# A change to a kernel

A Trainium2 kernel in raw Bass. Each change is traced through the code before it is run; then its result is given, and at the end why.

## The inputs

From the reference program:

~~~python
kernel_name = 'mk_xattn_ffn_d2_seqx_r8_6f5bc6'
~~~

The reference program's inputs, by name, type and shape:

~~~text
x: float32 [4, 256, 256]
ctx_2048: float32 [4, 512, 256]
mask_BxS2_ik0: int32 [4, 512]
L0_xattn_Wq: float32 [256, 256]
L0_xattn_bq: float32 [256]
L0_xattn_Wk: float32 [256, 256]
L0_xattn_bk: float32 [256]
L0_xattn_Wv: float32 [256, 256]
L0_xattn_bv: float32 [256]
L0_xattn_Wo: float32 [256, 256]
L0_xattn_bo: float32 [256]
L0_xattn_ln_gamma: float32 [256]
L0_xattn_ln_beta: float32 [256]
L0_xattn_residual_scale: float32 []
L0_ffn_w_router: float32 [8, 256]
L0_ffn_wg: float32 [8, 640, 256]
L0_ffn_wu: float32 [8, 640, 256]
L0_ffn_wd: float32 [8, 256, 640]
L0_ffn_sg: float32 [2, 640, 256]
L0_ffn_su: float32 [2, 640, 256]
L0_ffn_sd: float32 [2, 256, 640]
L1_xattn_Wq: float32 [256, 256]
L1_xattn_bq: float32 [256]
L1_xattn_Wkv: float32 [256, 512]
L1_xattn_bkv: float32 [512]
L1_xattn_Wp: float32 [256, 256]
L1_xattn_bp: float32 [256]
L1_ffn_Wr: float32 [256, 8]
L1_ffn_Wg: float32 [8, 256, 176]
L1_ffn_Wu: float32 [8, 256, 176]
L1_ffn_Wd: float32 [8, 176, 256]
L1_ffn_Sg: float32 [256, 704]
L1_ffn_Su: float32 [256, 704]
L1_ffn_Sd: float32 [704, 256]
L1_ffn_Wsg: float32 [256, 1]
~~~

## The kernel

This version passes the check below. Parts that the changes do not touch are left out, as marked.

~~~python
import math
from contextlib import ExitStack
import concourse.bass as bass
from concourse import mybir
F32 = mybir.dt.float32
F32R = mybir.dt.float32r
BF16 = mybir.dt.bfloat16
F16 = mybir.dt.float16
I32 = mybir.dt.int32
ALU = mybir.AluOpType
ACT = mybir.ActivationFunctionType
AX = mybir.AxisListType
P = 128
BATCH, SEQ, KEYS, D = 4, 256, 512, 256
H, HD = 16, 16
NT = BATCH * SEQ // P
NK = BATCH * KEYS // P
KT = KEYS // P
QT = SEQ // P
C = D // P
ROW = 32
EPS = 1e-5
SHIFT = 1280.0
MAGIC = 1.5 * 2.0 ** 23
# ... lines 25 to 35 left out
        self.ring, self.ahead, self.before, self.after = ring, ahead, before, after
        self.reach, self.last = ring // steps, NE + before + after - 1
# ... lines 38 to 47 left out
ROWS = {n: i * D for i, n in enumerate(("bv0", "bo0", "gamma", "beta", "bq1", "bk1", "bv1", "bp1"))}
def warm_up(pe, bank, lhs, rhs, matmuls=10):
    for _ in range(matmuls):
        pe.matmul(bank, lhs, rhs, start=True, stop=True)
# ... lines 52 to 55 left out
        self.eng, self.sh = eng, sh
    def __call__(self, ins):
        self.each((ins,))
    def each(self, instructions):
        for ins in instructions:
            self.sh.dve_steps += 1
            ins.then_inc(self.sh.dve_step, 1)
        self.eng.wait_ge(self.sh.dve_step, self.sh.dve_steps)
def transpose_split_pe(pe, sh, turn, source, banks, halves=(0, 1)):
    for half in halves:
# ... lines 66 to 71 left out
def transpose_split_act(act, sh, turn, banks, halves=(0, 1)):
    for half in halves:
# ... lines 74 to 78 left out
def transpose_split_dve(dve, sh, turn, banks, halves=(0, 1)):
    for half in halves:
# ... lines 81 to 85 left out
def three_pass(pe, out, lhs, rhs, start, stop, check=True):
    last = None
    for c in range(C):
        (l_hi, l_lo), (r_hi, r_lo) = lhs(c), rhs(c)
        for n, (a, b) in enumerate(((l_hi, r_hi), (l_hi, r_lo), (l_lo, r_hi))):
            last = pe.matmul(out, a, b, start=start and c == 0 and n == 0, stop=stop and c == C - 1 and n == 2,
                             skip_group_check=not check)
    return last
def weight(sh, name, c, lo=0, hi=None):
    at, cols = WEIGHTS[name]
    layer, at = (1, at - CUT) if at >= CUT else (0, at)
    a = at + c * cols + lo
    b = at + c * cols + (cols if hi is None else hi)
    return sh.w_hi[layer][:, a:b], sh.w_lo[layer][:, a:b]
# ... lines 100 to 116 left out
        def sb(name, shape, dt=F32):
            return ctx.enter_context(nc.sbuf_tensor(f"{name}_{tag}", shape, dt))
        self.sh, self.layer, self.experts = sh, layer, experts
        self.heads_turn, self.turn = (1, 2) if layer == 0 else (4, 5)
# ... lines 121 to 129 left out
        sh = self.sh
# ... lines 131 to 172 left out
        sh, at = self.sh, ROWS["beta" if self.layer == 0 else "bp1"]
# ... lines 174 to 176 left out
        own, at = slice(2 * pair, 2 * pair + 2), ROWS["gamma"]
# ... lines 178 to 182 left out
        tiles, own = range(half * NT // 2, (half + 1) * NT // 2), self.own(half)
# ... lines 184 to 187 left out
        own = self.own(half)
# ... lines 189 to 196 left out
        sh, delta = self.sh, self.delta
# ... lines 198 to 209 left out
        for half in range(2):
# ... lines 211 to 223 left out
        def sb(name, shape, dt=F32):
            return ctx.enter_context(nc.sbuf_tensor(f"{name}_{tag}", shape, dt))
        self.sh, self.router, self.experts = sh, router, experts
        self.turn, self.layer = (2, 0) if router == "r0" else (5, 1)
# ... lines 228 to 242 left out
        sh, cols = self.sh, slice(half * 512, (half + 1) * 512)
# ... lines 244 to 249 left out
        sh, wide = self.sh, self.wide
        logits_moved, logits_turned = sh.router[1:3]
        for half in range(2):
# ... lines 253 to 258 left out
        sh, rank, chosen = self.sh, self.rank, self.chosen
# ... lines 260 to 287 left out
        sh, router, layer, experts = self.sh, self.router, self.layer, self.experts
# ... lines 289 to 322 left out
        sh, experts, picks, parts, sums = self.sh, self.experts, self.picks, self.parts, self.sums
# ... lines 324 to 357 left out
def attention0_block(nc, sh, dram, sem):
    W = QT * P
# ... lines 360 to 362 left out
    flat_parts = {"flat_q": nc.dram_tensor("flat_q_halves", (2, 2, P, W), F32, kind="Internal").ap(),
                  "flat_k": nc.dram_tensor("flat_k_halves", (2, 2, P, KEYS), F32, kind="Internal").ap()}
    with ExitStack() as ctx:
        def sb(name, shape, dt=F32):
            return ctx.enter_context(nc.sbuf_tensor(name, shape, dt))
# ... lines 368 to 374 left out
        ctx_raw = sb("ctx_raw", [P, C, KEYS])
        ctx_hi, ctx_lo = sb("ctx_hi", [P, C, KEYS], F32R), sb("ctx_lo", [P, C, KEYS], F32R)
        flat_q = [sb(f"flat_q{i}", [P, W], F32R) for i in range(2)]
        flat_k = [sb(f"flat_k{i}", [P, KEYS], F32R) for i in range(2)]
        queries = [sb(f"queries{i}", [P, H // 2, W], F32R) for i in range(2)]
# ... lines 380 to 385 stand in the diff
        score = [ctx.enter_context(nc.psum_tensor(f"score0_{i}", [P, 4, W], F32)) for i in range(2)]
        out = [ctx.enter_context(nc.psum_tensor(f"out0_{i}", [P, 512], F32)) for i in range(2)]
        xt_banks = [score[n // 2][:, n % 2 * 2:n % 2 * 2 + 2, :].rearrange("p a n -> p (a n)") for n in range(4)]
        ctx_in, ctx_hi_done, ctx_split, clip_turn = sem("ctx_in"), sem("ctx_hi_done"), sem("ctx_split"), sem("clip_turn")
# ... lines 390 to 395 left out
        with nc.Block() as block:
            @block.sync
            def _(sp):
                sp.dma_start(sh.x[:, :, :], dram["x"]).then_inc(x_in, 16)
                sp.dma_start(weights_raw[:, 0:CUT], dram["weights"][:, 0:CUT]).then_inc(w0_in, 16)
                sp.dma_start(ctx_raw[:, :, :], dram["ctx"][0]).then_inc(ctx_in, 16)
                sp.dma_start(sh.rows[:, :], dram["rows"].to_broadcast([P, len(ROWS) * D])).then_inc(rows_in, 16)
                sp.dma_start(weights_raw[:, CUT:], dram["weights"][:, CUT:]).then_inc(w1_in, 16)
                def to_slots(n, half, turn):
# ... lines 405 to 413 left out
                    for slot in range(SLOTS):
                        for i in range(2):
                            rows = slice(slot * ROW + i * HD, slot * ROW + (i + 1) * HD)
                            sp.dma_start(queries[half][rows, i::2, :].bitcast(F32), flat_parts["flat_q"][half, slot // 2].rearrange(
                                "(k i d) n -> i d k n", i=2, d=HD)[i]).then_inc(slots_in[half], 16)
                    sp.wait_ge(flat_out[1], 32 * n + 32)
                    for slot in range(SLOTS):
                        rows = slice(slot * ROW, (slot + 1) * ROW)
                        sp.dma_start(keys[half][rows, :, :].bitcast(F32), flat_parts["flat_k"][half, slot % 2].rearrange(
                            "(k r) n -> r k n", r=ROW)).then_inc(slots_in[half], 16)
                def load_ctx(batch):
                    sp.wait_ge(ctx_split, batch)
                    sp.dma_start(ctx_raw[:, :, :], dram["ctx"][batch % BATCH]).then_inc(ctx_in, 16)
                sp.wait_ge(zeroed, 2)
# ... lines 428 to 433 stand in the diff
                    to_slots(2 * b + 3, 1, b + 1)
                to_slots(2 * BATCH - 2, 0, BATCH - 1)
# ... lines 436 to 438 left out
                sp.wait_ge(ctx_in, 16 * BATCH)
            @block.gpsimd
            def _(pool):
                pool.memset(sh.ident[:, :], 0.0).then_inc(pool_set, 1)
# ... lines 443 to 445 left out
                for i in range(2):
                    pool.memset(queries[i][:, :, :].bitcast(F32), 0.0).then_inc(zeroed, 1)
# ... lines 448 to 630 left out
            def _(dve):
# ... lines 632 to 637 left out
                def take_values(pair, count):
                    dve.wait_ge(v_done, count)
                    bias = sh.rows[:, ROWS["bv0"]:ROWS["bv0"] + D].rearrange("p (h d) -> p h d", h=H)
# ... lines 641 to 644 left out
                def finish(group, batch, quad):
                    dve.wait_ge(turn_done, group + 3)
                    turned = proj[1][:, 0:QT * P].rearrange("p (t h d) -> p t h d", t=QT, h=4)
# ... lines 648 to 677 left out
                for i in range(2):
                    dve.memset(values[:, 2 * i:2 * i + 2, :, HD:HD + 1], 1.0).then_inc(init, 1)
                dve.wait_ge(init, 5)
                dve.sem_inc(exp_done, 2)
                dve.sem_inc(pv_done, 2)
                dve.sem_inc(turn_free, 1)
# ... lines 684 to 688 left out
                dve.tensor_scalar(sh.exp_max[:, :, 0], mask_f[:, :], EXP_CLIP, EXP_FLOOR, ALU.mult,
                                  ALU.add).then_inc(mask_set, 1)
                dve.memset(sh.exp_min[:, :], EXP_FLOOR).then_inc(mask_set, 1)
                dve.wait_ge(rows_in, 16)
                take_values(0, 1)
# ... lines 694 to 699 stand in the diff
                        if more and g % 2:
                            low(2 * b + g // 2 + 2, g // 2)
                        if more and g == 3:
                            take_values(0, 2 * b + 3)
                        if g == 0:
                            take_values(1, 2 * b + 2)
                            if more:
                                dve.wait_ge(ctx_in, 16 * b + 32)
                                split(b + 1)
                        batch = b if g else (b + BATCH - 1) % BATCH
# ... lines 710 to 716 left out
class Experts:
    def __init__(self, nc, ctx, sem, ffn):
        w, S, tag = ffn.width, ffn.ring, ffn.name
        def sb(n, shape, dt=F32):
            return ctx.enter_context(nc.sbuf_tensor(f"{n}_{tag}", shape, dt))
# ... lines 722 to 724 left out
        self.hi = [sb(f"weights_hi{k}", [P, self.gu_cols + D], F32R) for k in range(S)]
        self.lo = [sb(f"weights_lo{k}", [P, self.gu_cols + D], F32R) for k in range(S)]
# ... lines 727 to 748 left out
def experts_block(nc, sh, dram, sem, own, tag_n, router, out=None, ctx_early=None):
    ffn = own.ffn
    w, K, S, L, tag = ffn.width, ffn.steps, ffn.ring, ffn.ahead, ffn.name
    HALF = NT * P // 2
    TH = NT // 2
# ... lines 754 to 762 left out
    with ExitStack() as ctx:
        def sb(n, shape, dt=F32):
            return ctx.enter_context(nc.sbuf_tensor(f"{n}_{tag}", shape, dt))
        raw, hi, lo = own.raw, own.hi, own.lo
# ... lines 767 to 776 left out
        gate = [ctx.enter_context(nc.psum_tensor(f"gate{i}_{tag}", [P, 512], F32)) for i in range(2)]
        up = [ctx.enter_context(nc.psum_tensor(f"up{i}_{tag}", [P, 512], F32)) for i in range(2)]
# ... lines 779 to 781 left out
        first = routing.layer == 0
        blank = rows_out[0][:, :, :].rearrange("p s d -> p (s d)")
        blank_set, rows_blank = (sem("blank_set"), sem("rows_blank")) if first else (None, None)
        pair, turn_bank, row_y = (gate[0], up[0], gate[1]), up[1], (y[2], y[3], y[0])
# ... lines 786 to 800 left out
        def nth(step, it=0):
# ... lines 802 to 1144 left out
                    mix(3)
                    dve.wait_ge(mixed, 8 * TQ)
def keys_queries1_block(nc, sh, dram, sem):
# ... lines 1148 to 1155 stand in the diff
            return ctx.enter_context(nc.sbuf_tensor(f"{n}_k1", shape, dt))
        ctx_hi, ctx_lo = sb("ctx_hi", [P, C, KEYS], F32R), sb("ctx_lo", [P, C, KEYS], F32R)
        ctx_raw = [sh.heads[:, b * NT // 2:(b + 1) * NT // 2, :].rearrange("p t d -> p (t d)").rearrange(
            "p (c n) -> p c n", c=C) for b in range(2)]
        room = sh.q_stack[:, :, :].rearrange("p a n -> p (a n)").bitcast(F32).rearrange("p (i n) -> p i n", i=4)
        keys, scaled, parts = (room[:, i, :].rearrange("p (h d) -> p h d", d=HD) for i in range(1, 4))
        stage, stage_int = sh.q_stage[:, 0:KH, :, :], sh.q_stage[:, KH:2 * KH, :, :]
# ... lines 1163 to 1193 stand in the diff
            def _(pool):
                def thrice(tile):
                    return tile[:, :].unsqueeze(2).to_broadcast([P, KH, 3])
                def inverse_parts(batch):
                    pool.wait_ge(inverse_ready, batch + 1)
                    pool.wait_ge(turned, batch * 2 * TB + 1)
                    pool.tensor_copy(stage_int[:, :, 3, 0:3], thrice(inverse)).then_inc(parts_set, 1)
                    pool.wait_ge(parts_set, 4 * batch + 5)
                    pool.tensor_tensor(rest[:, :], inverse[:, :], stage_int[:, :, 3, 0], ALU.subtract).then_inc(parts_set, 1)
                    pool.wait_ge(parts_set, 4 * batch + 6)
                    pool.tensor_copy(stage_int[:, :, 3, 3:6], thrice(rest)).then_inc(parts_set, 1)
                    pool.wait_ge(parts_set, 4 * batch + 7)
                    pool.tensor_tensor(stage_int[:, :, 3, 6:9], thrice(rest), stage_int[:, :, 3, 3:6],
                                       ALU.subtract).then_inc(parts_set, 1)
                pool.sem_inc(parts_set, 4)
# ... lines 1209 to 1211 left out
                for batch in range(1, BATCH):
                    pool.wait_ge(ctx_in, 16 * batch + 16)
# ... lines 1214 to 1220 stand in the diff
                        pool.memset(sh.v_int[:, :, :, HD:], 0.0).then_inc(stage_set, 1)
                    inverse_parts(batch - 1)
                inverse_parts(BATCH - 1)
                pool.wait_ge(stage_done, BATCH)
                pool.wait_ge(ints_staged, BATCH + 1)
                pool.memset(q_ints[:, :, 3, :], 0.0).then_inc(stage_set, 1)
                pool.wait_ge(v_most_ready, 1)
                pool.partition_all_reduce(sh.v_scale[:, :], sh.v_inverse[:, :], P, bass.bass_isa.ReduceOp.max).then_inc(
                    v_scale_step, 1)
                pool.wait_ge(v_scale_step, 1)
                pool.tensor_scalar(sh.v_scale[:, :], sh.v_scale[:, :], 1.0 / 127.0, 1e-8, ALU.mult,
                                   ALU.max).then_inc(v_scale_step, 1)
                pool.wait_ge(turned, TURNS + 1)
                pool.memset(sh.q_stage[:, :, 3, :], 0.0).then_inc(stage_set, 1)
                pool.wait_ge(stage_set, 5)
                pool.wait_ge(v_scale_step, 2)
            @block.tensor
            def _(pe):
                pe.sem_inc(kv_done, 1)
# ... lines 1240 to 1261 stand in the diff
                        add_bias(kv[:, t // 2, (t % 2) * D:(t % 2 + 1) * D], 0, D, t % 2 == 0)
                    for t in range(NT):
                        cols, out = slice(t * P, (t + 1) * P), kv[:, t // 2, (t % 2) * D:(t % 2 + 1) * D]
                        last = three_pass(pe, out, lambda c: (sh.xt_hi[:, c, cols], sh.xt_lo[:, c, cols]),
                                          lambda c: weight(sh, "q1", c), start=False, stop=True, check=False)
                        if t % 4 == 3:
                            last.then_inc(q_done, 1)
                def turn_keys(b):
                    pe.wait_ge(sh.lo_ready, 4 * 2 * C)
                    pe.wait_ge(stage_done, b + 1)
                    pe.wait_ge(ints_staged, b + 2)
                    pe.wait_ge(parts_set, 4 * b + 8)
                    for n in range(2 * TB):
                        pe.wait_ge(stacked, b * 2 * TB + n + 1)
# ... lines 1276 to 1286 stand in the diff
                    turn_keys(b)
# ... lines 1288 to 1299 stand in the diff
            @block.scalar
            def _(act):
# ... lines 1302 to 1319 stand in the diff
                    act.activation(stage_int[:, :, 0:3, :], scaled[:, :, :].unsqueeze(2).to_broadcast([P, KH, 3, HD]),
                                   ACT.Copy).then_inc(ints_staged, 1)
                    for n in range(2 * TB):
# ... lines 1323 to 1336 stand in the diff
                    return tile[:, :].unsqueeze(2).to_broadcast([P, KH, HD])
                def by_tile(tile):
                    return tile.rearrange("p (k h) d -> p k h d", k=KT)
                step = Chain(dve, sh)
                dve.sem_inc(ints_staged, 1)
# ... lines 1342 to 1354 stand in the diff
                        nonlocal n
                        n += 1
                        ins.then_inc(dve_step, 1)
                        dve.wait_ge(dve_step, b * STEPS + n)
                    dve.wait_ge(ints_staged, b + 1)
                    for half in range(2):
                        own = slice(half * KT // 2, (half + 1) * KT // 2)
                        dve.wait_ge(kv_done, b * KT + half * KT // 2 + KT // 2 + 1)
# ... lines 1363 to 1365 left out
                    dve.wait_ge(parts_set, 4 * b + 4)
                    key_step(dve.reciprocal(inverse[:, :], scale[:, :]))
                    dve.sem_inc(inverse_ready, 1)
                    dve.tensor_tensor(by_tile(scaled), kv_keys, by_tile(over(inverse)), ALU.mult).then_inc(kv_read, 1)
                    own = values[:, b * KT:(b + 1) * KT, :] if isinstance(b, int) else values[:, bass.ds(b * KT, KT), :]
                    dve.tensor_copy(own, kv[:, :, D:2 * D]).then_inc(kv_read, 1)
                    dve.wait_ge(kv_read, 2 * b + 4)
                    key_step(dve.tensor_scalar(scaled[:, :, :], scaled[:, :, :], MAGIC, -MAGIC, ALU.add, ALU.add))
                    dve.sem_inc(ints_ready, 1)
                    own = sh.k_scale[:, b * KT:(b + 1) * KT, :] if isinstance(b, int) else sh.k_scale[:, bass.ds(b * KT, KT), :]
                    key_step(dve.tensor_copy(own, scale[:, :].rearrange("p (k h) -> p k h", k=KT)))
                    key_step(dve.tensor_tensor(keys[:, :, :], scaled[:, :, :], over(scale), ALU.mult))
                    dve.wait_ge(turned, b * 2 * TB + 1)
                    key_step(dve.tensor_copy(stage[:, :, 0, :], keys[:, :, :]))
# ... lines 1380 to 1418 stand in the diff
    CHUNKS = NK
    UNITS = HALF * NK * P // 512
    STEPS = GROUPS * CHUNKS
    AHEAD = CHUNKS + 5
    QW = HALF * P
    EXPS, ROUNDED, SCORES = 4, 6, 3
    TURN_AT, OUT_AT, TAKE_AT = 14, 6, 1
    with ExitStack() as ctx:
        def sb(n, shape, dt=F32):
            return ctx.enter_context(nc.sbuf_tensor(f"{n}_a1", shape, dt))
        exps = [sh.exps[:, i, :, :] for i in range(EXPS)]
        rounded = [sb(f"rounded{i}", [P, 2, QW], F16) for i in range(ROUNDED - 2)]
        rounded += [sh.rows[:, i * QW:(i + 1) * QW].bitcast(F16).rearrange("p (h q) -> p h q", h=2) for i in range(2)]
        q_now = [sb(f"q_now{i}", [P, QW], BF16) for i in range(2)]
        most = [sb(f"most{i}", [P, HALF, 2, UNITS // HALF]) for i in range(2)]
# ... lines 1434 to 1439 left out
        look = [ctx.enter_context(nc.psum_tensor(f"look{i}", [P, 2, 512], F32)) for i in range(2)]
        score = [ctx.enter_context(nc.psum_tensor(f"score1_{i}", [P, 512], F32)) for i in range(SCORES)]
        out = ctx.enter_context(nc.psum_tensor("out1", [P, 512], F32))
        look_done, look_read, top_done, shift_set = (sem(f"{n}_a1") for n in ("look_done", "look_read", "top_done", "shift_set"))
        score_done, exp_done, round_done = sem("score_done_a1"), sem("exp_done_a1"), sem("round_done")
# ... lines 1445 to 1450 stand in the diff
            group, c = step // CHUNKS, step % CHUNKS
            if step + AHEAD < GROUPS * UNITS:
                if c == OUT_AT + 1 and group:
                    same_bank.add(len(fills))
# ... lines 1455 to 1460 left out
        place, bank_of, freed, last_in, now = {}, {}, {}, {}, 1
        for at, fill in enumerate(fills):
            now = now if at in same_bank else 1 - now
# ... lines 1464 to 1467 left out
        with nc.Block() as block:
            @block.tensor
            def _(pe):
                def look_scores(n, heads):
# ... lines 1472 to 1475 left out
                    for h in heads:
                        rows = slice(64 * h, 64 * h + 64)
                        last = pe.matmul(look[bank_of[fill]][:, h, :], sh.q_stack[rows, t * PAIRS + p, :],
# ... lines 1479 to 1484 stand in the diff
                    pe.wait_ge(shift_set, 6 * group + 6)
                    bank = look[bank_of[fill]][:, 0, 0:QW // 2].bitcast(BF16)
                    for t in range(HALF):
                        row = (half * HALF + t) * H + 2 * p
# ... lines 1489 to 1502 left out
                def scores(step, h):
# ... lines 1504 to 1508 left out
                    rows = slice(64 * h, 64 * h + 64)
                    pe.matmul(score[n % SCORES][:, :], sh.ki_stack[rows, group % PAIRS, c * P:(c + 1) * P],
                              q_now[group % 2][rows, :], start=True, stop=True).then_inc(score_done, 1)
                def sums(first, part):
# ... lines 1513 to 1516 left out
                    for i in range(2):
                        for h in range(2):
                            rows = slice((2 * i + h) * ROW, (2 * i + h + 1) * ROW)
# ... lines 1520 to 1523 left out
                def weigh(first):
                    group, c = first // CHUNKS, first % CHUNKS
                    pe.wait_ge(round_done, first + 2)
                    for shifted in (True, False) if c % 8 == 6 else (True,):
                        for i in range(2):
                            for h in range(2):
                                rows, head = slice((2 * i + h) * ROW, (2 * i + h + 1) * ROW), 2 * (group % PAIRS) + h
                                if not shifted:
                                    rows = slice(rows.start, rows.start + HD)
                                last = pe.matmul(out[rows, :],
                                                 sh.v_int[:, c + i, head, :] if shifted else v_sums[:, c // 8, i, head, :],
                                                 rounded[(first + i) % ROUNDED][:, h, :] if shifted else back[:, :],
                                                 start=False, stop=c == CHUNKS - 2 and not shifted, skip_group_check=True)
# ... lines 1537 to 1547 stand in the diff
                    if step < STEPS:
                        scores(step, 0)
                    if ahead:
                        look_scores(step + AHEAD, (1, 0))
                    if step < STEPS:
# ... lines 1553 to 1570 left out
            def _(pool):
                def set_shift(group):
                    p, half = pair_half(group)
                    rows = slice(half * HALF, (half + 1) * HALF)
                    stage = sh.q_stage[:, :, :, :].rearrange("p (t h) a d -> p t h a d", h=H)[
                        :, rows, 2 * p:2 * p + 2, 3, 0:9].rearrange("p t h (a b) -> p t h b a", b=3)
                    scale = sh.q_scale_neg[:, :, 0].rearrange("p (t h) -> p t h", h=H)[:, rows, 2 * p:2 * p + 2]
# ... lines 1578 to 1622 left out
                for step in range(STEPS):
# ... lines 1624 to 1626 left out
                    pool.tensor_scalar(rounded[step % ROUNDED][:, :, :], exps[step % EXPS][:, :, :], 1.0,
                                       -SHIFT if step // 2 % 2 else SHIFT, ALU.mult, ALU.add).then_inc(round_done, 1)
# ... lines 1629 to 1635 left out
            def _(act):
                act.wait_ge(init, 5)
                for i in range(KT):
                    own = sh.v_int[:, i * BATCH:(i + 1) * BATCH, :, 0:HD]
                    act.wait_ge(v_scaled, i + 1)
                    act.activation(own, sh.values[:, i * BATCH:(i + 1) * BATCH, :].rearrange(
# ... lines 1642 to 1647 stand in the diff
                    if step < STEPS:
                        if step >= EXPS:
                            act.wait_ge(sums_done, 2 * ((step - EXPS) // 2) + 2)
                            act.wait_ge(round_done, step - EXPS + 1)
                        for h in range(2):
                            act.wait_ge(score_done, 2 * step + h + 1)
                            act.activation(exps[step % EXPS][:, h, :], score[(2 * step + h) % SCORES][:, :], ACT.Exp,
                                           scale=sh.k_scale[:, c, 2 * (group % PAIRS) + h:2 * (group % PAIRS) + h + 1]
                                           ).then_inc(exp_done, 1)
                    if c == TAKE_AT and group >= 1:
# ... lines 1658 to 1660 left out
                        act.activation(taken[:, :], out[:, :], ACT.Copy).then_inc(out_taken, 1)
            @block.vector
            def _(dve):
# ... lines 1664 to 1681 left out
                def finish(group):
                    (p, half), at = pair_half(group), place["out", group]
                    got = look[bank_of["out", group]][:, 0, 0:2 * ROW * HALF].rearrange("p (t h d) -> p t h d", t=HALF, h=2)
# ... lines 1685 to 1706 left out
def build_program(nc, dram, out):
    with ExitStack() as ctx:
        def sb(name, shape, dt=F32):
            return ctx.enter_context(nc.sbuf_tensor(name, shape, dt))
        def sem(name):
            return ctx.enter_context(nc.semaphore(name))
        sh = Shared()
        sh.dve_step, sh.dve_steps = sem("dve_step"), 0
        sh.std_asked, sh.std_ready, sh.xn_ready, sh.turned, sh.hi_ready, sh.lo_ready = (
            sem(n) for n in ("std_asked", "std_ready", "xn_ready", "xn_turned", "hi_ready", "lo_ready"))
# ... lines 1717 to 1723 stand in the diff
        w1_hi, w1_lo = sb("w1_hi", [P, WCOLS - CUT], F32R), sb("w1_lo", [P, WCOLS - CUT], F32R)
        sh.xt_hi, sh.xt_lo = sb("xt_hi", [P, C, NT * P], F32R), sb("xt_lo", [P, C, NT * P], F32R)
        sh.rows, sh.rs, sh.rs_bo = sb("rows", [P, len(ROWS) * D]), sb("rs", [P, 1]), sb("rs_bo", [P, D])
        sh.bias_q0, sh.bias_k0 = sb("bias_q0", [P, C]), sb("bias_k0", [P, C])
        sh.exp_max, sh.exp_min = sb("exp_max", [P, NK, 1]), sb("exp_min", [P, 1])
        sh.ident, sh.ident_bf, sh.ident_half = sb("ident", [P, P]), sb("ident_bf", [P, P], BF16), sb("ident_half", [P, P], F16)
        sh.priority = sb("priority", [P, NE])
        sh.before_me, sh.all_ones = sb("before_me", [P, P], BF16), sb("all_ones", [P, P], BF16)
        sh.tile_no = sb("tile_no", [P, TILES])
        sh.rows_in = nc.dram_tensor("expert_rows_in", (TILES + 3, TILE // P, P, D), F32, kind="Internal").ap()
        sh.rows_out = nc.dram_tensor("expert_rows_out", (TILES + 1, TILE // P, P, D), F32, kind="Internal").ap()
# ... lines 1735 to 1741 left out
        with ExitStack() as second:
            def sb2(name, shape, dt=F32):
                return second.enter_context(nc.sbuf_tensor(name, shape, dt))
# ... lines 1745 to 1792 left out
def kernel(**inputs):
# ... lines 1794 to 1802 left out
    dram["flat_k"] = nc.dram_tensor("flat_k_parts", (2, P, KEYS), F32, kind="Internal").ap()
# ... lines 1804 to 1807 left out
~~~

## The check

Each version is built for the chip and then run in the instruction-level simulator with its race detector on. The run must end, and the outputs must be finite and agree with the reference within bounds. A version can fail by a data race, a semaphore race, a deadlock, NaN or inf, wrong values, a read of memory that it has not written, or a refusal by the build. The simulator fills memory that was never written with NaN and refuses most reads of bytes that still belong to an earlier tile.

## Change 1, to the kernel above

~~~diff
--- before.py
+++ after.py
@@ -380,6 +380,7 @@
         keys = [sb(f"keys{i}", [P, H // 4, KEYS], F32R) for i in range(2)]
         values = sb("values", [P, KT, H, ROW])
         exp_max_now = sb("exp_max_now", [P, KT])
+        bias_hi, bias_lo = sb("bias_hi", [1, 3 * D], F32R), sb("bias_lo", [1, 3 * D], F32R)
         probs = [sb(f"probs{i}", [P, 4, W]) for i in range(KT)]
         outs, recip = sb("outs0", [P, W]), sb("recip0", [P, QT, 4])
         proj = [ctx.enter_context(nc.psum_tensor(f"proj{i}", [P, 512], F32)) for i in range(2)]
@@ -428,6 +429,9 @@
                 to_slots(0, 0, None)
                 load_ctx(1)
                 to_slots(1, 1, None)
+                sp.wait_ge(sh.bias_moved, 2)
+                for i, part in enumerate((bias_hi, bias_lo)):
+                    sp.dma_start(sh.bias_rows[i:i + 1, :], part[:, :].bitcast(F32)).then_inc(sh.bias_moved, 16)
                 with sp.Fori(0, BATCH - 2) as b:
                     to_slots(2 * b + 2, 0, b + 1)
                     load_ctx(b + 2)
@@ -694,6 +698,10 @@
                 step(dve.tensor_scalar(sh.rs[:, :], sh.rs[:, :], 0.0, 0.3, ALU.max, ALU.min))
                 step(dve.tensor_scalar(sh.rs_bo[:, :], sh.rows[:, ROWS["bo0"]:ROWS["bo0"] + D], sh.rs[:, 0:1],
                                        None, ALU.mult))
+                bias = sh.rows[0:1, ROWS["bq1"]:ROWS["bq1"] + 3 * D]
+                dve.tensor_copy(bias_hi[:, :], bias).then_inc(sh.bias_moved, 1)
+                dve.wait_ge(sh.bias_moved, 1)
+                dve.tensor_tensor(bias_lo[:, :], bias, bias_hi[:, :].bitcast(F32), ALU.subtract).then_inc(sh.bias_moved, 1)
                 def batch_steps(b, more):
                     for g in range(QUADS):
                         group, par = QUADS * b + g, g % 2
@@ -1148,8 +1156,9 @@
     KH = KT * H
     TH = NT * H
     TB = H // 4
-    STEPS = 11
+    STEPS = 13
     TURNS = BATCH * 2 * TB
+    BANKS = 4
     QTURNS = TH // 16
     with ExitStack() as ctx:
         def sb(n, shape, dt=F32):
@@ -1163,31 +1172,36 @@
         scale, inverse, rest = sb("scale", [P, KH]), sb("inverse", [P, KH]), sb("rest", [P, KH])
         values = sh.values
         ones, bias_parts = sb("ones", [2, P], F32R), sb("bias_parts", [2, 3 * D], F32R)
-        bias = sh.rows[0:2, ROWS["bq1"]:ROWS["bq1"] + 3 * D]
-        queries = sh.heads[:, :, :].rearrange("p t (h d) -> p (t h) d", h=H)
+        most_now = sh.rows[:, 0:D]
+        heads_halves = [sh.heads[:, i * NT // 2:(i + 1) * NT // 2, :].rearrange("p t (h d) -> p (t h) d", h=H)
+                        for i in range(2)]
+        rounded = heads_halves
+        queries = sh.rows[:, 0:4 * D].rearrange("p (i d) -> p i d", d=HD), heads_halves[0]
         q_inverse = sb("q_inverse", [P, TH])
         q_ints = sh.q_stack[:, :, :].rearrange("p a (h x d) -> p (a h) x d", h=2, x=4)
         stats, aggr = sb("stats", [P, NT, 6]), sb("aggr", [P, NT, 2])
         rstd, xn, minus_mean = sb("rstd", [P, NT]), sh.values[:, NK - NT:NK, :], sb("minus_mean", [P, NT])
         kv = ctx.enter_context(nc.psum_tensor("kv", [P, KT, 2 * D], F32))
-        turn = [ctx.enter_context(nc.psum_tensor(f"turn{i}_k1", [P, 8 * P], BF16)) for i in range(2)]
-        xt_banks = [ctx.enter_context(nc.psum_tensor(f"xt_bank{n}_k1", [P, 512], F32)) for n in range(2)]
-        xt_banks += [tile[:, :].bitcast(F32) for tile in turn]
+        turn = [ctx.enter_context(nc.psum_tensor(f"turn{i}_k1", [P, 8 * P], BF16)) for i in range(BANKS)]
+        xt_banks = [tile[:, :].bitcast(F32) for tile in turn]
         kv_keys = kv[:, :, 0:D].rearrange("p k (h d) -> p k h d", d=HD)
         q_bank = kv[:, :, :].rearrange("p k (h d) -> p (k h) d", d=HD)
         ctx_in, ctx_hi_done, ctx_split = sh.ctx_in, sem("ctx_hi_k1"), sem("ctx_split_k1")
         kv_done, kv_read, dve_step = sem("kv_done"), sem("kv_read"), sem("dve_step_k1")
         ints_ready, ints_staged, stage_set = sem("ints_ready_k1"), sem("ints_staged_k1"), sem("stage_set")
         stage_done, turned, stacked = sem("stage_done_k1"), sem("turned_k1"), sem("stacked_k1")
-        inverse_ready, parts_set, bias_set, mean_ready = (
-            sem("inverse_ready"), sem("parts_set"), sem("bias_set"), sh.mean_ready)
-        q_done, q_read, staged, v_most_ready, v_scale_step = (
-            sem(n) for n in ("q_done", "q_read", "staged_q1", "v_most_ready", "v_scale_step"))
+        inverse_ready, parts_set, bias_moved, mean_ready = (
+            sem("inverse_ready"), sem("parts_set"), sh.bias_moved, sh.mean_ready)
+        q_done, q_rounded, staged, v_most_ready, v_scale_step = (
+            sem(n) for n in ("q_done", "q_rounded", "staged_q1", "v_most_ready", "v_scale_step"))
+        sh.query_turns = turned, stacked, q_ints, TURNS
         with nc.Block() as block:
             @block.sync
             def _(sp):
+                sp.wait_ge(bias_moved, 34)
+                sp.dma_start(bias_parts[:, :].bitcast(F32), sh.bias_rows).then_inc(bias_moved, 16)
                 for b in range(2, BATCH):
-                    sp.wait_ge(ctx_split, b - 1)
+                    sp.wait_ge(ctx_split, b)
                     sp.wait_ge(ctx_in, 16 * b)
                     sp.dma_start(ctx_raw[b % 2], dram["ctx"][b]).then_inc(ctx_in, 16)
             @block.gpsimd
@@ -1214,7 +1228,7 @@
                     pool.wait_ge(kv_done, KT * batch + 1)
                     pool.tensor_scalar(ctx_hi[:, :, :], ctx_raw[batch % 2], 1.0, 0.0, ALU.mult,
                                        ALU.add).then_inc(ctx_hi_done, 1)
-                    pool.wait_ge(ctx_hi_done, batch + C)
+                    pool.wait_ge(ctx_hi_done, batch + C + 1)
                     pool.tensor_tensor(ctx_lo[:, :, :], ctx_raw[batch % 2], ctx_hi[:, :, :].bitcast(F32),
                                        ALU.subtract).then_inc(ctx_split, 1)
                     if batch == 1:
@@ -1240,22 +1254,30 @@
                 pe.sem_inc(turned, 1)
                 def add_bias(out, lo, hi, start=True, stop=False):
                     return pe.matmul(out, ones[:, :], bias_parts[:, lo:hi], start=start, stop=stop, skip_group_check=True)
+                def project_first():
+                    pe.wait_ge(kv_read, 2)
+                    for c in range(C):
+                        pe.wait_ge(ctx_split, c + 1)
+                        hi, lo = weight(sh, "kv1", c)
+                        for kt in range(KT):
+                            rows = slice(kt * P, (kt + 1) * P)
+                            for n, (a, b) in enumerate(((ctx_hi, hi), (ctx_hi, lo), (ctx_lo, hi))):
+                                pe.matmul(kv[:, kt, :], a[:, c, rows], b, start=c == 0 and n == 0, stop=False,
+                                          skip_group_check=True)
+                            if c == C - 1:
+                                if kt == 0:
+                                    pe.wait_ge(ctx_hi_done, C + 1)
+                                    pe.wait_ge(bias_moved, 50)
+                                add_bias(kv[:, kt, :], D, 3 * D, start=False, stop=True).then_inc(kv_done, 1)
                 def project(batch):
-                    first = isinstance(batch, int)
-                    pe.wait_ge(ctx_split, batch + 1)
+                    pe.wait_ge(ctx_split, batch + 2)
                     pe.wait_ge(kv_read, 2 * batch + 2)
-                    if not first:
-                        for kt in range(KT):
-                            add_bias(kv[:, kt, :], D, 3 * D)
+                    for kt in range(KT):
+                        add_bias(kv[:, kt, :], D, 3 * D)
                     for kt in range(KT):
                         rows = slice(kt * P, (kt + 1) * P)
-                        last = three_pass(pe, kv[:, kt, :], lambda c: (ctx_hi[:, c, rows], ctx_lo[:, c, rows]),
-                                          lambda c: weight(sh, "kv1", c), start=first, stop=not first, check=False)
-                        if first and kt == 0:
-                            pe.wait_ge(bias_set, 4)
-                        if first:
-                            last = add_bias(kv[:, kt, :], D, 3 * D, start=False, stop=True)
-                        last.then_inc(kv_done, 1)
+                        three_pass(pe, kv[:, kt, :], lambda c: (ctx_hi[:, c, rows], ctx_lo[:, c, rows]),
+                                   lambda c: weight(sh, "kv1", c), start=False, stop=True, check=False).then_inc(kv_done, 1)
                 def project_queries():
                     pe.wait_ge(kv_read, 2 * BATCH + 2)
                     for t in range(NT):
@@ -1276,11 +1298,12 @@
                         for j in range(2 * KT):
                             hp, kt = 2 * (n % TB) + j // KT, j % KT
                             at = kt * H + 2 * hp
-                            last = pe.transpose(turn[n % 2][:, j * P:(j + 1) * P],
+                            last = pe.transpose(turn[n % BANKS][:, j * P:(j + 1) * P],
                                                 (stage, stage_int)[n // TB][:, at:at + 2, :, :].rearrange("p h a d -> p (h a d)"),
                                                 sh.ident_bf[:, :])
                         last.then_inc(turned, 1)
-                project(0)
+                warm_up(pe, xt_banks[3], sh.w_hi[1][:, 0:P], sh.w_hi[1][:, 0:2 * D], 6)
+                project_first()
                 transpose_split_pe(pe, sh, 3, xn, xt_banks)
                 with pe.Fori(0, BATCH - 1) as b:
                     project(b + 1)
@@ -1288,12 +1311,12 @@
                 project_queries()
                 turn_keys(BATCH - 1)
                 pe.wait_ge(stage_set, 4)
-                for n in range(QTURNS):
-                    pe.wait_ge(staged, n // (QTURNS // 2) + 1)
+                pe.wait_ge(staged, 1)
+                for n in range(QTURNS // 2):
                     pe.wait_ge(stacked, TURNS + n + 1)
                     for j in range(8):
                         pair = 8 * n + j
-                        last = pe.transpose(turn[n % 2][:, j * P:(j + 1) * P],
+                        last = pe.transpose(turn[n % BANKS][:, j * P:(j + 1) * P],
                                             q_ints[:, 2 * pair:2 * pair + 2, :, :].rearrange("p h a d -> p (h a d)"),
                                             sh.ident_bf[:, :])
                     last.then_inc(turned, 1)
@@ -1302,18 +1325,14 @@
                 act.wait_ge(ctx_in, 16)
                 for c in range(C):
                     act.activation(ctx_hi[:, c, :], ctx_raw[0][:, c, :], ACT.Copy).then_inc(ctx_hi_done, 1)
-                act.activation(ones[:, :], sh.ident[0:2, :], ACT.Copy, bias=1.0, scale=0.0).then_inc(bias_set, 1)
-                act.activation(bias_parts[:, :], bias, ACT.Copy).then_inc(bias_set, 1)
+                act.activation(ones[:, :], sh.ident[0:2, :], ACT.Copy, bias=1.0, scale=0.0).then_inc(ctx_hi_done, 1)
                 norm_act(act, sh, 5, rstd)
                 act.wait_ge(mean_ready, 5)
                 for t in range(NT):
                     act.activation(xn[:, t, :], sh.x[:, t, :], ACT.Identity, scale=rstd[:, t:t + 1],
                                    bias=minus_mean[:, t:t + 1]).then_inc(sh.xn_ready, 1)
-                    if t == 0:
-                        act.wait_ge(bias_set, 3)
-                        act.activation(bias_parts[0:1, :], bias[0:1, :], ACT.Copy).then_inc(bias_set, 1)
                 transpose_split_act(act, sh, 3, xt_banks)
-                act.sem_inc(stacked, 2)
+                act.sem_inc(stacked, BANKS)
                 with act.Fori(0, BATCH) as b:
                     act.wait_ge(ints_ready, b + 1)
                     act.wait_ge(turned, b * 2 * TB + 1)
@@ -1323,14 +1342,20 @@
                         act.wait_ge(turned, b * 2 * TB + n + 2)
                         pair = 2 * (n % TB)
                         act.activation((sh.k_stack, sh.ki_stack)[n // TB][:, pair:pair + 2, bass.ds(b * KEYS, KEYS)],
-                                       turn[n % 2][:, :].rearrange("p (h k) -> p h k", h=2),
+                                       turn[n % BANKS][:, :].rearrange("p (h k) -> p h k", h=2),
                                        ACT.Copy).then_inc(stacked, 1)
-                act.wait_ge(ctx_split, BATCH)
-                for n in range(QTURNS):
-                    act.wait_ge(turned, TURNS + n + 2)
-                    act.activation(sh.q_stack[:, 8 * n:8 * n + 8, :], turn[n % 2][:, :].rearrange("p (h k) -> p h k", h=8),
-                                   ACT.Copy).then_inc(stacked, 1)
-                act.wait_ge(stacked, 2 + TURNS + QTURNS)
+                for half in range(2):
+                    act.wait_ge(q_rounded, half + 1)
+                    act.activation(q_ints[:, half * TH // 2:(half + 1) * TH // 2, 0:3, :],
+                                   rounded[half].unsqueeze(2).to_broadcast([P, TH // 2, 3, HD]), ACT.Copy).then_inc(staged, 1)
+                    if half == 0:
+                        for n in range(QTURNS // 2):
+                            act.wait_ge(turned, TURNS + n + 2)
+                            act.activation(sh.q_stack[:, 8 * n:8 * n + 8, :],
+                                           turn[n % BANKS][:, :].rearrange("p (h k) -> p h k", h=8),
+                                           ACT.Copy).then_inc(stacked, 1)
+                act.wait_ge(staged, 2)
+                act.wait_ge(stacked, BANKS + TURNS + QTURNS // 2)
             @block.vector
             def _(dve):
                 def over(tile):
@@ -1342,13 +1367,11 @@
                 dve.sem_inc(kv_read, 2)
                 for c in range(C):
                     dve.wait_ge(ctx_hi_done, c + 1)
-                    last = dve.tensor_tensor(ctx_lo[:, c, :], ctx_raw[0][:, c, :], ctx_hi[:, c, :].bitcast(F32), ALU.subtract)
-                last.then_inc(ctx_split, 1)
+                    dve.tensor_tensor(ctx_lo[:, c, :], ctx_raw[0][:, c, :], ctx_hi[:, c, :].bitcast(F32),
+                                      ALU.subtract).then_inc(ctx_split, 1)
                 norm_dve(dve, step, sh, 5, sh.x, stats, aggr, rstd)
                 dve.scalar_tensor_tensor(out=minus_mean[:, :], in0=aggr[:, :, 0], scalar=-1.0, in1=rstd[:, :],
                                          op0=ALU.mult, op1=ALU.mult).then_inc(mean_ready, 1)
-                dve.wait_ge(bias_set, 2)
-                dve.tensor_tensor(bias_parts[:, :], bias, bias_parts[:, :].bitcast(F32), ALU.subtract).then_inc(bias_set, 1)
                 def make_keys(b):
                     n = 0
                     def key_step(ins):
@@ -1380,39 +1403,56 @@
                     key_step(dve.tensor_tensor(parts[:, :, :], keys[:, :, :], stage[:, :, 0, :], ALU.subtract))
                     key_step(dve.tensor_copy(stage[:, :, 1, :], parts[:, :, :]))
                     key_step(dve.tensor_tensor(stage[:, :, 2, :], parts[:, :, :], stage[:, :, 1, :], ALU.subtract))
+                    dve.sem_inc(stage_done, 1)
+                    own = values[:, b * KT:(b + 1) * KT, :] if isinstance(b, int) else values[:, bass.ds(b * KT, KT), :]
+                    most = sh.v_inverse[:, :] if isinstance(b, int) else most_now
+                    key_step(dve.tensor_reduce(most, own.rearrange("p k j -> p j k"), AX.X, ALU.max,
+                                               apply_absolute_value=True))
+                    key_step(dve.tensor_tensor(sh.v_inverse[:, :], sh.v_inverse[:, :], most, ALU.max))
                     assert n == STEPS
-                    dve.sem_inc(stage_done, 1)
                 make_keys(0)
                 transpose_split_dve(dve, sh, 3, xt_banks)
                 with dve.Fori(1, BATCH) as b:
                     make_keys(b)
-                dve.tensor_reduce(sh.v_inverse[:, :], values[:, :, :].rearrange("p k j -> p j k"), AX.X, ALU.max,
-                                  apply_absolute_value=True).then_inc(v_most_ready, 1)
+                dve.sem_inc(v_most_ready, 1)
                 dve.wait_ge(ints_staged, BATCH + 1)
-                dve.wait_ge(ctx_split, BATCH)
-                for half in range(2):
+                dve.wait_ge(ctx_split, BATCH + 1)
+                def half_of(half):
                     own = slice(half * TH // 2, (half + 1) * TH // 2)
-                    got, q_scale = q_bank[:, own, :], sh.q_scale[:, own, 0]
+                    return own, sh.q_scale[:, own, 0]
+                def round_queries(half):
+                    own, q_scale = half_of(half)
+                    got, now = q_bank[:, own, :], rounded[half]
                     dve.wait_ge(q_done, half + 1)
                     step(dve.tensor_reduce(q_scale, got, AX.X, ALU.max, apply_absolute_value=True))
                     step(dve.tensor_scalar(q_scale, q_scale, HD ** -0.5 / 127.0, 1e-8, ALU.mult, ALU.max))
                     step(dve.reciprocal(q_inverse[:, own], q_scale))
                     step(dve.tensor_scalar(q_inverse[:, own], q_inverse[:, own], HD ** -0.5, None, ALU.mult))
-                    now, parts_now = queries[:, own, :], sh.q_stage[:, own, :, :]
                     step(dve.tensor_tensor(now, got, q_inverse[:, own].unsqueeze(2).to_broadcast([P, TH // 2, HD]), ALU.mult))
-                    step.each(dve.tensor_scalar(q_ints[:, own, part, :], now, MAGIC, -MAGIC, ALU.add, ALU.add)
-                              for part in range(3))
-                    dve.sem_inc(staged, 1)
                     step(dve.tensor_scalar(now, now, MAGIC, -MAGIC, ALU.add, ALU.add))
-                    step(dve.tensor_tensor(now, now, q_scale.unsqueeze(2).to_broadcast([P, TH // 2, HD]), ALU.mult))
-                    dve.wait_ge(turned, TURNS + 1)
+                    dve.sem_inc(q_rounded, 1)
+                def scale_queries(half):
+                    own, q_scale = half_of(half)
+                    step(dve.tensor_tensor(queries[half], rounded[half],
+                                           q_scale.unsqueeze(2).to_broadcast([P, TH // 2, HD]), ALU.mult))
+                def split_queries(half):
+                    own, now = half_of(half)[0], queries[half]
+                    parts_now = sh.q_stage[:, own, :, :]
                     step(dve.tensor_copy(parts_now[:, :, 0, :], now))
                     step(dve.tensor_tensor(now, now, parts_now[:, :, 0, :], ALU.subtract))
                     step(dve.tensor_copy(parts_now[:, :, 1, :], now))
                     step(dve.tensor_tensor(parts_now[:, :, 2, :], now, parts_now[:, :, 1, :], ALU.subtract))
+                round_queries(0)
+                scale_queries(0)
+                round_queries(1)
+                dve.wait_ge(turned, TURNS + 1)
+                split_queries(0)
+                dve.wait_ge(staged, 1)
+                scale_queries(1)
                 step(dve.tensor_scalar(sh.q_scale_neg[:, :, 0], sh.q_scale[:, :, 0], -1.0, None, ALU.mult))
                 dve.wait_ge(v_scale_step, 2)
                 step(dve.reciprocal(sh.v_inverse[:, :], sh.v_scale[:, :]))
+                split_queries(1)
 def attention1_block(nc, sh, sem):
     PAIRS, HALF = H // 2, NT // 2
     GROUPS = 2 * PAIRS
@@ -1445,6 +1485,10 @@
         sums_done, pv_done, out_taken, heads_done, scaled = (
             sem(f"{n}_a1") for n in ("sums_done", "pv_done", "out_taken", "heads_done", "scaled"))
         init, recip_done = sem("init_a1"), sem("recip_done_a1")
+        turned, stacked, q_ints, key_turns = sh.query_turns
+        query_bank = [tile[:, :].bitcast(BF16) for tile in score]
+        TURNS_AT = (2, 4, 6, 8)
+        stacked_last = 4 + key_turns + 2 * len(TURNS_AT)
         fills = [("look", n) for n in range(UNITS)] + [("turn", 0)] + [("look", n) for n in range(UNITS, AHEAD)]
         same_bank = set()
         for step in range(STEPS):
@@ -1479,6 +1523,14 @@
                                          sh.k_stack[rows, p, kc * 512:(kc + 1) * 512], start=True, stop=True)
                     if len(heads) == 2 or heads[0] == 0:
                         last.then_inc(look_done, 1)
+                def turn_second_half(i):
+                    pe.wait_ge(stacked, stacked_last - len(TURNS_AT) + i + 1 - SCORES)
+                    for j in range(8):
+                        pair = 8 * (len(TURNS_AT) + i) + j
+                        last = pe.transpose(query_bank[i % SCORES][:, j * P:(j + 1) * P],
+                                            q_ints[:, 2 * pair:2 * pair + 2, :, :].rearrange("p h a d -> p (h a d)"),
+                                            sh.ident_bf[:, :])
+                    last.then_inc(turned, 1)
                 def turn_queries(group):
                     (p, half), fill = pair_half(group), ("turn", group)
                     pe.wait_ge(look_read, freed[fill])
@@ -1537,11 +1589,14 @@
                     last.then_inc(pv_done, 1)
                 for n in range(UNITS):
                     look_scores(n, (1, 0))
+                    if n in TURNS_AT:
+                        turn_second_half(TURNS_AT.index(n))
                 for n in range(UNITS, AHEAD):
                     if n == UNITS:
                         turn_queries(0)
                     look_scores(n, (1, 0))
                 pe.wait_ge(init, 10)
+                pe.wait_ge(stacked, stacked_last)
                 for step in range(STEPS + 4):
                     group, c = step // CHUNKS, step % CHUNKS
                     ahead = step + AHEAD < GROUPS * UNITS
@@ -1642,6 +1697,11 @@
                         "p k (h d) -> p k h d", h=H), ACT.Identity, bias=v_shift[:, 0:1]).then_inc(v_offset, 1)
                     act.wait_ge(v_offset, i + 1)
                     act.activation(own, own, ACT.Identity, bias=v_shift[:, 1:2]).then_inc(v_ready, 1)
+                    n = len(TURNS_AT) + i
+                    act.wait_ge(turned, key_turns + n + 2)
+                    act.activation(sh.q_stack[:, 8 * n:8 * n + 8, :],
+                                   query_bank[i % SCORES].rearrange("p (h k) -> p h k", h=8),
+                                   ACT.Copy).then_inc(stacked, 1)
                 act.wait_ge(init, 10)
                 for step in range(STEPS + TAKE_AT + 1):
                     group, c = step // CHUNKS, step % CHUNKS
@@ -1717,7 +1777,8 @@
         sh.router = [sem(n) for n in ("logits_ready", "logits_moved", "logits_turned", "exp_asked", "exp_ready",
                                       "chosen_ready", "rank_ready")]
         sh.places = [sem(n) for n in ("rank_read", "placed", "tiles_known")]
-        sh.mean_ready, sh.ctx_in = sem("mean_ready"), sem("ctx_in_k1")
+        sh.mean_ready, sh.ctx_in, sh.bias_moved = sem("mean_ready"), sem("ctx_in_k1"), sem("bias_moved")
+        sh.bias_rows = nc.dram_tensor("bias_rows", (2, 3 * D), F32, kind="Internal").ap()
         sh.projected = sem("out_done"), sem("row_added")
         sh.fetched = [sem(f"fetched{q}") for q in range(4)]
         sh.x, sh.heads = sb("x", [P, NT, D]), sb("heads", [P, NT, D])
~~~

### Trace

1. Hunks in order.
 - attention0: new SBUF `bias_hi`, `bias_lo` [1, 768]. sp stores both to DRAM `bias_rows`; DVE fills them. Semaphore `bias_moved`.
 - k1 constants: `STEPS` 13, `BANKS` 4.
 - k1 buffers: `most_now` and `queries[0]` in `sh.rows`, `rounded` in `sh.heads`, `turn` with four banks that also serve as `xt_banks`.
 - k1 sp: load of `bias_parts`; `ctx_split` thresholds up by one. Pool: `ctx_hi_done` threshold up by one.
 - k1 PE: `warm_up`, `project_first`, `project`, `n % BANKS`, only four query turns.
 - k1 ACT: `ones` counts on `ctx_hi_done`; ACT writes `q_ints`.
 - k1 DVE: per-chunk `ctx_split`, running maximum in `make_keys`, queries split into three functions.
 - attention1: the last four query turns go through the `score` banks, copied by ACT.
 - build: `bias_moved` and `bias_rows`.

2. Bias in attention0. DVE has passed `dve.wait_ge(rows_in, 16)`. It writes `bias_hi` (count 1), waits for 1, then writes `bias_lo` (count 2). sp does `sp.wait_ge(sh.bias_moved, 2)` and then sends two DMAs, so the count ends at 34. No DMA increment can meet the waits for 1 or 2, because both DMAs are issued after 2. In k1 sp waits for 34, the full sum of both, and the load brings 50. PE waits for 50. Rows are hi then lo, and `ones` has two rows, so the product is hi + lo. Values and counts close.

3. Can the sp wait for 2 stall? It stands after `to_slots(1, 1, None)`. DVE needs the first values and its `step` chain before it, and no printed line makes those depend on a later sp load. The printed lines show no cycle.

4. Lifetime of `bias_hi` and `bias_lo`. The DMAs read them, and the next wait for 34 is on sp in k1, after attention0 has released its tensors. Do later tensors land there? Before them come `ctx_raw` 4 KiB, `ctx_hi` and `ctx_lo` 8, `flat_q` 2, `flat_k` 4, `queries` 16, `keys` 16 and `values` 8, plus unseen ones, so they lie at least 58 KiB above the block's base. k1's own tensors come to about 14 KiB. The expert tensors and the `second` stack are placed by left-out lines, and so is whatever a Block's end does about DMA. The Trainium skill's DMA page says only the full completion count shows that a DMA has finished, so this stays an open risk with no proven overlap.

5. `ctx_hi_done`. ACT gives 1, 2 for the chunks and 3 for `ones`. Pool batch 1 gives 4, and Pool waits for 1 + C + 1 = 4. Could Pool's increment meet PE's wait for 3? Pool first waits `kv_done` 5, whose last four increments come after that PE wait. Closed.

6. `ctx_split`. DVE gives 1 and 2, Pool 3, 4, 5. `project(1)` waits 3, `project(3)` waits 5, and the DVE query part waits `BATCH + 1` = 5. sp for b=2 waits 2 (batch 0 split), for b=3 waits 3 (batch 1 split). All match.

7. `project_first`. Each `kt` owns one 2 KiB bank. c=0, n=0 has start=True once per bank, and the rest accumulate. Chunk c is read after `ctx_split` c+1, which DVE gives after ACT's hi. The bias matmul ends each bank and increments: `kv_done` 1 + 4 = 5. `make_keys(0)` waits 3 and 5. Correct.

8. PSUM in k1: `kv` 4 banks + `turn` 4 = 8 banks, which fits. `warm_up` writes bank 3, and the PE transposes overwrite it later on the same in-order engine. Key turns start after `lo_ready` 16, so every xt bank has been read out by then. `stacked` starts at 4: n=3 waits 4, n=4 waits 5, which is the copy out of bank 0. Query turn n waits 33+n, and 32 is a multiple of 4, so the bank and its previous copy agree.

9. `make_keys`. The old 11 steps plus reduce and max give 13 = `STEPS`. `values` is complete by `dve.wait_ge(kv_read, 2 * b + 4)`. For b=0 the reduce fills `v_inverse`, and the max with itself keeps it. In the loop `most_now` is written before it is read, with `key_step` waiting between. `xn` sits in value tiles 8 to 15, while batch 0 reduces tiles 0 to 3 only. `stage_done` now precedes the two new steps but follows the last stage write and its wait. Pool's all-reduce waits `v_most_ready`, sent after the last step.

10. Overwriting `sh.rows[:, 0:4 * D]`: does anyone need gamma or beta afterwards? The passing attention1 already uses columns 0 to 1023 for `rounded`, the same extent, and bq1 to bv1 begin at 1024. The biases were copied in attention0. No printed reader stands between.

11. `sh.heads` in the query part. Both `ctx_raw` halves are finished at `ctx_split` 5. DVE rounds half 0 into heads half 0, scales it into rows, then rounds half 1 into heads half 1. `scale_queries(1)` overwrites heads half 0, which ACT reads for `q_ints`; `dve.wait_ge(staged, 1)` covers this. ACT's read of half 1 runs beside DVE reads only and ends before `act.wait_ge(staged, 2)`.

12. `q_ints` overlays the old `keys`, `scaled` and `parts`. ACT writes after `q_rounded` 1, which follows all DVE key work and `ints_staged` 5. Pool's memset touches part 3, ACT parts 0 to 2. PE waits both `stage_set` 4 and `staged` 1. ACT copies turn n back over pairs 8n to 8n+7, after PE has read them. ACT's second-half staging covers pairs 32 to 63, disjoint from pairs 0 to 31. `q_stage` is written after `turned` 33 by DVE in parts 0 to 2.

13. attention1. At entry `turned` = 37 and `stacked` = 40. `stacked_last` = 4 + 32 + 8 = 44. PE waits 38, 39, 40, 41 for i = 0 to 3; only i=3 reuses bank 0, and 41 is the copy of i=0. ACT waits 38 to 41 on `turned`. A score bank of 512 F32 is 1024 BF16, eight turns of 128. `scores` start after `stacked` 44, so ACT has left those banks.

14. Do early look-aheads read untransposed queries? `AHEAD` = 21 units with `UNITS` = 16, so groups 0 and 1. `group % PAIRS` names the heads, so by that indexing both belong to half 0, pairs 0 to 31, already stacked. `pair_half` itself is left out.

15. Could the new waits lock? PE at n=8 waits for ACT's copy 0, which needs `v_scaled` 1 and `turned` 38; the latter is given at n=2. The producer of `v_scaled` is left out. Only its first value is needed there and nothing printed ties it to later looks.

16. Operands. The transposes keep BF16 in and out, DMA touches only SBUF and DRAM, Pool gets no PSUM operand, and the F32R load uses the same bitcast as the `keys` loads. Space grows by 6 KiB in attention0; the total cannot be formed from the printed lines.

17. Weighing. Every count, bank and alias that can be traced closes. The riskiest new overwrite is heads half 0 in `scale_queries(1)`, closed by `dve.wait_ge(staged, 1)`. The remaining doubt is a possible race from step 4, where `bias_hi` may be reused before any engine sees 34. The forecast is a pass with that reservation.

Verdict before the run: it passes the check (chance of passing: 66 in 100).

### Result

The version passed the check. It also gave the right result on a Trainium2 chip.

## Why change 1 passed

A near version failed with a semaphore race:

~~~text
SemaphoreRace: Activation (I-4456) increments semaphore 119:bias_moved from 50 to 51 and is not ordered after SP (I-3997)'s wait for it >= 34, which can be met by SP (I-101) (incremented it to 18), SP (I-102) (incremented it to 34) and also by SP (I-101) (incremented it to 18), SP (I-102) (incremented it to 34) and this update: on hardware the wait may pass after either.
~~~

From that version to this one:

~~~diff
--- before.py
+++ after.py
@@ -1229,5 +1229,5 @@
                     pool.tensor_scalar(ctx_hi[:, :, :], ctx_raw[batch % 2], 1.0, 0.0, ALU.mult,
                                        ALU.add).then_inc(ctx_hi_done, 1)
-                    pool.wait_ge(ctx_hi_done, batch + C)
+                    pool.wait_ge(ctx_hi_done, batch + C + 1)
                     pool.tensor_tensor(ctx_lo[:, :, :], ctx_raw[batch % 2], ctx_hi[:, :, :].bitcast(F32),
                                        ALU.subtract).then_inc(ctx_split, 1)
@@ -1267,5 +1267,6 @@
                             if c == C - 1:
                                 if kt == 0:
-                                    pe.wait_ge(bias_moved, 51)
+                                    pe.wait_ge(ctx_hi_done, C + 1)
+                                    pe.wait_ge(bias_moved, 50)
                                 add_bias(kv[:, kt, :], D, 3 * D, start=False, stop=True).then_inc(kv_done, 1)
                 def project(batch):
@@ -1325,5 +1326,5 @@
                 for c in range(C):
                     act.activation(ctx_hi[:, c, :], ctx_raw[0][:, c, :], ACT.Copy).then_inc(ctx_hi_done, 1)
-                act.activation(ones[:, :], sh.ident[0:2, :], ACT.Copy, bias=1.0, scale=0.0).then_inc(bias_moved, 1)
+                act.activation(ones[:, :], sh.ident[0:2, :], ACT.Copy, bias=1.0, scale=0.0).then_inc(ctx_hi_done, 1)
                 norm_act(act, sh, 5, rstd)
                 act.wait_ge(mean_ready, 5)
@@ -1524,5 +1525,5 @@
                         last.then_inc(look_done, 1)
                 def turn_second_half(i):
-                    pe.wait_ge(stacked, stacked_last - 2 * len(TURNS_AT) + i + 1 + len(TURNS_AT) - SCORES)
+                    pe.wait_ge(stacked, stacked_last - len(TURNS_AT) + i + 1 - SCORES)
                     for j in range(8):
                         pair = 8 * (len(TURNS_AT) + i) + j
~~~

The fragile place is the semaphore that carries the bias rows through DRAM. DVE brings `bias_moved` to 1 and 2, and SP's two stores bring it to 34. In `keys_queries1_block` `sp.wait_ge(bias_moved, 34)` guards the load of `bias_parts`, which brings 50.

In the near version ACT's `ones` write also incremented `bias_moved`, and nothing ordered it after SP's wait. The message states the rule: SP's wait for 34 could be met by I-101 and I-102, or by those two and I-4456's update.

The Trainium skill's DMA page shows why that matters. A store's 16 counts do not all arrive at once, so in general an unordered 1 can stand in for a count that is still missing, and a load that relies on the wait could then read stale rows.

Here `ones` ends in `.then_inc(ctx_hi_done, 1)`, so 34 needs both stores in full. PE waits `ctx_hi_done` 3 and `bias_moved` 50. The moved count is safe too: Pool's next `ctx_hi_done` increment follows `kv_done` 5, whose last four counts come after PE's wait. Pool's own threshold became `batch + C + 1`, 4 for batch 1. The `stacked` expression is the same number in both versions.

The trace in hindsight. The forecast was right. Step 2 decided it, by counting 2, 34 and 50; step 5 closed the moved increment with `kv_done` 5. Step 17 ranked the `heads` overwrite as riskiest, while the near version broke on `bias_moved`.
Step 4 is slightly false: "come to about 14 KiB"; the printed k1 tensors sum to 13,376 bytes, 13.1 KiB, before any padding.
Steps 3, 4, 10, 14 and 15 leaned on left-out lines. The pass settles the doubts about a stall and about reuse of `bias_hi` for the simulator; for the chip there is one correct run.

To carry over. When a producer's increment is added to a semaphore that already counts DMA completions, check for every earlier wait on that semaphore that it is ordered after the wait or after the increments that the wait counts; otherwise it can stand in for a DMA's missing count. After moving it to another semaphore, recount the thresholds there and check the same ordering.
